# Ordering the ScalarE side of the PNA pass after the own-feature products, before its PSUM staging of gathered rows

A Trainium2 kernel in raw Bass, reviewed for correctness before it was run.

## The reference

~~~python
import numpy as np
import jax
import jax.numpy as jnp
def _softmax(x, axis=-1):
    return jax.nn.softmax(x, axis=axis)
def _gelu(x):
    return jax.nn.gelu(x, approximate=True)
def _silu(x):
    return jax.nn.silu(x)
def _sigmoid(x):
    return jax.nn.sigmoid(x)
def _layernorm(x, axis=-1, eps=1e-05):
    m = jnp.mean(x, axis=axis, keepdims=True)
    v = jnp.var(x, axis=axis, keepdims=True)
    return (x - m) / jnp.sqrt(v + eps)
def _scatter_add(tgt, idx, src, axis=0):
    return tgt.at[idx].add(src)
def _segment_sum(src, seg, n):
    return jax.ops.segment_sum(src, seg, n)
kernel_name = 'mk_gnn_preln_d4_gnn_r32_5c0426'
def setup_inputs(seed: int=0):
    np.random.seed(seed)
    _w = jnp.asarray
    def _rec_inputs():
        import jax
        import jax.numpy as jnp
        _gk = jax.random.key(seed)
        x = -0.000202 + 1 * jax.random.normal(jax.random.fold_in(_gk, 1), (3125, 128), jnp.float32)
        src = jax.random.randint(jax.random.fold_in(_gk, 2), (100000,), 0, 3125, jnp.int32)
        dst = jax.random.randint(jax.random.fold_in(_gk, 3), (100000,), 0, 3125, jnp.int32)
        _o = jnp.argsort(dst, stable=True)
        src = src[_o]
        dst = dst[_o]
        return (x, src, dst)
    x, src, dst = _rec_inputs()
    def _L0_gnn_setup():
        import jax, jax.numpy as jnp
        import numpy as np
        N_NODES = 50000
        N_EDGES = 25000
        D_IN = 128
        D_OUT = 128
        key = jax.random.key(seed)
        k1, k2, k3, k4, k5 = jax.random.split(key, 5)
        feature = jax.random.normal(k1, (N_NODES, D_IN), dtype=jnp.float32)
        W = jax.random.normal(k2, (D_OUT, D_IN), dtype=jnp.float32) * (1.0 / np.sqrt(D_IN))
        b = jax.random.normal(k3, (D_OUT,), dtype=jnp.float32) * 0.01
        src = jax.random.randint(k4, (N_EDGES,), 0, N_NODES, dtype=jnp.int32)
        dst = jax.random.randint(k5, (N_EDGES,), 0, N_NODES, dtype=jnp.int32)
        return {'feature': feature, 'W': W, 'b': b, 'src': src, 'dst': dst}
    _L0_gnn_all = _L0_gnn_setup()
    _L0_gnn_in = {k: v for k, v in _L0_gnn_all.items() if k in ('W', 'b')}
    del _L0_gnn_all
    def _L1_gnn_setup():
        import jax, jax.numpy as jnp
        import numpy as np
        NEG_SLOPE = 0.2
        EPS = 1e-16
        N_NODES = 3125
        N_EDGES = 50000
        D = 128
        H = 4
        C = 32
        L = 3
        def _gat_layer(h, src, dst, Ws, Wd, a_s, a_d, bias):
            N = h.shape[0]
            xs = (h @ Ws).reshape(N, H, C)
            xd = (h @ Wd).reshape(N, H, C)
            alpha_s = jnp.sum(xs * a_s, axis=-1)
            alpha_d = jnp.sum(xd * a_d, axis=-1)
            e = alpha_s[src] + alpha_d[dst]
            e = jax.nn.leaky_relu(e, NEG_SLOPE)
            emax = jax.ops.segment_max(e, dst, num_segments=N)
            ex = jnp.exp(e - emax[dst])
            denom = jax.ops.segment_sum(ex, dst, num_segments=N)
            alpha = ex / (denom[dst] + EPS)
            msg = xs[src] * alpha[:, :, None]
            out = jax.ops.segment_sum(msg, dst, num_segments=N)
            return out.reshape(N, H * C) + bias
        key = jax.random.key(seed)
        ks = jax.random.split(key, 7)
        x = jax.random.normal(ks[0], (N_NODES, D), dtype=jnp.float32)
        edge_index = jax.random.randint(ks[1], (2, N_EDGES), 0, N_NODES, dtype=jnp.int32)
        scale = 1.0 / np.sqrt(D)
        Ws = jax.random.normal(ks[2], (L, D, H * C), dtype=jnp.float32) * scale
        Wd = jax.random.normal(ks[3], (L, D, H * C), dtype=jnp.float32) * scale
        att_s = jax.random.normal(ks[4], (L, H, C), dtype=jnp.float32) * scale
        att_d = jax.random.normal(ks[5], (L, H, C), dtype=jnp.float32) * scale
        b = jnp.zeros((L, H * C), dtype=jnp.float32)
        return {'x': x, 'edge_index': edge_index, 'Ws': Ws, 'Wd': Wd, 'att_s': att_s, 'att_d': att_d, 'b': b}
    _L1_gnn_all = _L1_gnn_setup()
    _L1_gnn_in = {k: v for k, v in _L1_gnn_all.items() if k in ('Ws', 'Wd', 'att_s', 'att_d', 'b')}
    del _L1_gnn_all
    def _L2_gnn_setup():
        import jax, jax.numpy as jnp
        import numpy as np
        N, E, D, O = (50000, 25000, 128, 128)
        DELTA = 2.5
        BN_EPS = 1e-05
        key = jax.random.key(seed)
        ks = jax.random.split(key, 8)
        node_feat = jax.random.normal(ks[0], (N, D), dtype=jnp.float32)
        edge_index = jax.random.randint(ks[1], (2, E), 0, N, dtype=jnp.int64)
        M_w = jax.random.normal(ks[2], (D, 2 * D), dtype=jnp.float32) * (1.0 / np.sqrt(2 * D))
        M_b = jnp.zeros((D,), dtype=jnp.float32)
        U_in = (4 * 3 + 1) * D
        U_w = jax.random.normal(ks[3], (O, U_in), dtype=jnp.float32) * (1.0 / np.sqrt(U_in))
        U_b = jnp.zeros((O,), dtype=jnp.float32)
        bn_gamma = jnp.ones((O,), dtype=jnp.float32)
        bn_beta = jnp.zeros((O,), dtype=jnp.float32)
        return {'node_feat': node_feat, 'edge_index': edge_index, 'M_w': M_w, 'M_b': M_b, 'U_w': U_w, 'U_b': U_b, 'bn_gamma': bn_gamma, 'bn_beta': bn_beta}
    _L2_gnn_all = _L2_gnn_setup()
    _L2_gnn_in = {k: v for k, v in _L2_gnn_all.items() if k in ('M_w', 'M_b', 'U_w', 'U_b', 'bn_gamma', 'bn_beta')}
    del _L2_gnn_all
    def _L3_gnn_setup():
        import jax, jax.numpy as jnp
        import numpy as np
        N_NODES = 3125
        N_EDGES = 50000
        D = 128
        def sage_conv_mean(x, src, dst, W_neigh, W_root, b, num_nodes):
            msg = x[src]
            agg = jax.ops.segment_sum(msg, dst, num_segments=num_nodes)
            deg = jax.ops.segment_sum(jnp.ones((src.shape[0],), x.dtype), dst, num_segments=num_nodes)
            agg = agg / jnp.maximum(deg, 1.0)[:, None]
            return agg @ W_neigh + x @ W_root + b
        key = jax.random.key(seed)
        ks = jax.random.split(key, 7)
        s = 1.0 / np.sqrt(D)
        return {'x': jax.random.normal(ks[0], (N_NODES, D), jnp.float32), 'edge_index': jax.random.randint(ks[1], (2, N_EDGES), 0, N_NODES, jnp.int32), 'W1_neigh': jax.random.normal(ks[2], (D, D), jnp.float32) * s, 'W1_root': jax.random.normal(ks[3], (D, D), jnp.float32) * s, 'b1': jnp.zeros((D,), jnp.float32), 'W2_neigh': jax.random.normal(ks[4], (D, D), jnp.float32) * s, 'W2_root': jax.random.normal(ks[5], (D, D), jnp.float32) * s, 'b2': jnp.zeros((D,), jnp.float32)}
    _L3_gnn_all = _L3_gnn_setup()
    _L3_gnn_in = {k: v for k, v in _L3_gnn_all.items() if k in ('W1_neigh', 'W1_root', 'b1', 'W2_neigh', 'W2_root', 'b2')}
    del _L3_gnn_all
    return {'x': x, 'src': src, 'dst': dst, 'L0_gnn_W': _L0_gnn_in['W'], 'L0_gnn_b': _L0_gnn_in['b'], 'L1_gnn_Ws': _L1_gnn_in['Ws'], 'L1_gnn_Wd': _L1_gnn_in['Wd'], 'L1_gnn_att_s': _L1_gnn_in['att_s'], 'L1_gnn_att_d': _L1_gnn_in['att_d'], 'L1_gnn_b': _L1_gnn_in['b'], 'L2_gnn_M_w': _L2_gnn_in['M_w'], 'L2_gnn_M_b': _L2_gnn_in['M_b'], 'L2_gnn_U_w': _L2_gnn_in['U_w'], 'L2_gnn_U_b': _L2_gnn_in['U_b'], 'L2_gnn_bn_gamma': _L2_gnn_in['bn_gamma'], 'L2_gnn_bn_beta': _L2_gnn_in['bn_beta'], 'L3_gnn_W1_neigh': _L3_gnn_in['W1_neigh'], 'L3_gnn_W1_root': _L3_gnn_in['W1_root'], 'L3_gnn_b1': _L3_gnn_in['b1'], 'L3_gnn_W2_neigh': _L3_gnn_in['W2_neigh'], 'L3_gnn_W2_root': _L3_gnn_in['W2_root'], 'L3_gnn_b2': _L3_gnn_in['b2']}
def reference(x, src, dst, L0_gnn_W, L0_gnn_b, L1_gnn_Ws, L1_gnn_Wd, L1_gnn_att_s, L1_gnn_att_d, L1_gnn_b, L2_gnn_M_w, L2_gnn_M_b, L2_gnn_U_w, L2_gnn_U_b, L2_gnn_bn_gamma, L2_gnn_bn_beta, L3_gnn_W1_neigh, L3_gnn_W1_root, L3_gnn_b1, L3_gnn_W2_neigh, L3_gnn_W2_root, L3_gnn_b2):
    import jax
    import jax.numpy as jnp
    def _L0_gnn_ref(feature, W, b, src, dst):
        import jax, jax.numpy as jnp
        import numpy as np
        N_NODES = 50000
        N_EDGES = 25000
        D_IN = 128
        D_OUT = 128
        n = feature.shape[0]
        agg = jax.ops.segment_sum(feature[src], dst, num_segments=n)
        deg = jax.ops.segment_sum(jnp.ones_like(dst, dtype=feature.dtype), dst, num_segments=n)
        mean_h = agg / jnp.maximum(deg, 1.0)[:, None]
        h = jnp.where(deg[:, None] > 0, mean_h, feature)
        return jax.nn.relu(h @ W.T + b)
    def _L1_gnn_ref(x, edge_index, Ws, Wd, att_s, att_d, b):
        import jax, jax.numpy as jnp
        import numpy as np
        NEG_SLOPE = 0.2
        EPS = 1e-16
        N_NODES = 3125
        N_EDGES = 50000
        D = 128
        H = 4
        C = 32
        L = 3
        def _gat_layer(h, src, dst, Ws, Wd, a_s, a_d, bias):
            N = h.shape[0]
            xs = (h @ Ws).reshape(N, H, C)
            xd = (h @ Wd).reshape(N, H, C)
            alpha_s = jnp.sum(xs * a_s, axis=-1)
            alpha_d = jnp.sum(xd * a_d, axis=-1)
            e = alpha_s[src] + alpha_d[dst]
            e = jax.nn.leaky_relu(e, NEG_SLOPE)
            emax = jax.ops.segment_max(e, dst, num_segments=N)
            ex = jnp.exp(e - emax[dst])
            denom = jax.ops.segment_sum(ex, dst, num_segments=N)
            alpha = ex / (denom[dst] + EPS)
            msg = xs[src] * alpha[:, :, None]
            out = jax.ops.segment_sum(msg, dst, num_segments=N)
            return out.reshape(N, H * C) + bias
        src = edge_index[0]
        dst = edge_index[1]
        h = x
        for i in range(L):
            h = _gat_layer(h, src, dst, Ws[i], Wd[i], att_s[i], att_d[i], b[i])
            if i < L - 1:
                h = jax.nn.relu(h)
        return h
    def _L2_gnn_ref(node_feat, edge_index, M_w, M_b, U_w, U_b, bn_gamma, bn_beta):
        import jax, jax.numpy as jnp
        import numpy as np
        N, E, D, O = (50000, 25000, 128, 128)
        DELTA = 2.5
        BN_EPS = 1e-05
        src, dst = (edge_index[0], edge_index[1])
        n = node_feat.shape[0]
        f = jnp.concatenate([node_feat[src], node_feat[dst]], axis=-1)
        msg = f @ M_w.T + M_b
        deg = jax.ops.segment_sum(jnp.ones((msg.shape[0],), msg.dtype), dst, num_segments=n)
        denom = jnp.maximum(deg, 1.0)[:, None]
        ssum = jax.ops.segment_sum(msg, dst, num_segments=n)
        mean = ssum / denom
        has_edge = (deg > 0)[:, None]
        mx = jnp.where(has_edge, jax.ops.segment_max(msg, dst, num_segments=n), 0.0)
        mn = jnp.where(has_edge, jax.ops.segment_min(msg, dst, num_segments=n), 0.0)
        sq_mean = jax.ops.segment_sum(msg * msg, dst, num_segments=n) / denom
        var = jnp.maximum(sq_mean - mean * mean, 0.0)
        std = jnp.sqrt(var + 1e-30)
        h = jnp.concatenate([mean, mx, mn, std], axis=1)
        logd = jnp.log(deg + 1.0)
        amp = (logd / DELTA)[:, None]
        att = (DELTA / (logd + 1e-30))[:, None]
        h = jnp.concatenate([h, h * amp, h * att], axis=1)
        h = jnp.concatenate([node_feat, h], axis=-1) @ U_w.T + U_b
        h = h * jnp.asarray(1.0 / np.sqrt(n), h.dtype)
        mu = jnp.mean(h, axis=0)
        v = jnp.mean((h - mu) ** 2, axis=0)
        h = (h - mu) * jax.lax.rsqrt(v + BN_EPS) * bn_gamma + bn_beta
        return h
    def _L3_gnn_ref(x, edge_index, W1_neigh, W1_root, b1, W2_neigh, W2_root, b2):
        import jax, jax.numpy as jnp
        import numpy as np
        N_NODES = 3125
        N_EDGES = 50000
        D = 128
        def sage_conv_mean(x, src, dst, W_neigh, W_root, b, num_nodes):
            msg = x[src]
            agg = jax.ops.segment_sum(msg, dst, num_segments=num_nodes)
            deg = jax.ops.segment_sum(jnp.ones((src.shape[0],), x.dtype), dst, num_segments=num_nodes)
            agg = agg / jnp.maximum(deg, 1.0)[:, None]
            return agg @ W_neigh + x @ W_root + b
        src, dst = (edge_index[0], edge_index[1])
        n = x.shape[0]
        h = sage_conv_mean(x, src, dst, W1_neigh, W1_root, b1, n)
        h = jax.nn.relu(h)
        h = sage_conv_mean(h, src, dst, W2_neigh, W2_root, b2, n)
        return h
    edge_index = jnp.stack([src, dst])
    h = jnp.maximum(_layernorm(x, axis=-1), 0.0)
    x = x + _L0_gnn_ref(h, L0_gnn_W, L0_gnn_b, src, dst)
    h = jnp.maximum(_layernorm(x, axis=-1), 0.0)
    x = x + _L1_gnn_ref(h, edge_index, L1_gnn_Ws, L1_gnn_Wd, L1_gnn_att_s, L1_gnn_att_d, L1_gnn_b)
    h = jnp.maximum(_layernorm(x, axis=-1), 0.0)
    x = x + _L2_gnn_ref(h, edge_index, L2_gnn_M_w, L2_gnn_M_b, L2_gnn_U_w, L2_gnn_U_b, L2_gnn_bn_gamma, L2_gnn_bn_beta)
    h = jnp.maximum(_layernorm(x, axis=-1), 0.0)
    x = x + _L3_gnn_ref(h, edge_index, L3_gnn_W1_neigh, L3_gnn_W1_root, L3_gnn_b1, L3_gnn_W2_neigh, L3_gnn_W2_root, L3_gnn_b2)
    return x
_drawn_inputs = setup_inputs
def setup_inputs(seed=0):
    import zlib
    import numpy as np
    out = dict(_drawn_inputs(seed))
    spreads = {'L1_gnn_b': (0.0, 0.1),
     'L2_gnn_M_b': (0.0, 0.8),
     'L2_gnn_U_b': (0.0, 0.8),
     'L2_gnn_bn_gamma': (1.0, 0.2),
     'L2_gnn_bn_beta': (0.0, 0.1),
     'L3_gnn_b1': (0.0, 0.1),
     'L3_gnn_b2': (0.0, 0.1)}
    factors = {'L0_gnn_b': 8.0, 'L1_gnn_Wd': 8.0, 'L1_gnn_att_s': 7.516, 'L1_gnn_att_d': 8.0}
    for name, (base, spread) in spreads.items():
        noise = np.random.default_rng([zlib.crc32(name.encode()), seed]).standard_normal(out[name].shape)
        drawn = base * np.exp(spread * noise) if base else spread * noise
        out[name] = jnp.asarray(drawn.astype(out[name].dtype))
    for name, factor in factors.items():
        out[name] = (out[name] * factor).astype(out[name].dtype)
    return out
~~~

## The kernel before

This version failed with a data race:

~~~text
PsumBankConflict: PSUM bank conflict (core 0): Activation WRITE(psY0) and the earlier PE WRITE(psY0) both use PSUM bank 2, partitions 0-31, and nothing orders them: the earlier instruction is PE instruction #14851 and engine Activation is only synchronized with PE instructions through #14842. Two engines may not access one 2048-byte PSUM bank within the same 32-partition quadrant at the same time, reads included and whether or not their bytes overlap (here partitions 0-127 on PE and 0-127 on Activation): the bank is one single-ported RAM per partition and the hardware does not arbitrate. On trn2 the NEFF runs to completion and NRT reports TRAINIUM_NC_ERROR_TYPE_PSUM_COLLISION (NRT_EXEC_COMPLETED_WITH_ERR, code 1004), a colliding read can return corrupted data and a colliding Activation or DVE write is mostly dropped; measured for every pairing of a PE write, an Activation read or write and a DVE read or write in one block, clean across quadrants and across banks. Order the two with a semaphore wait, or put them on different banks. (neuron-cc's scheduler fences such pairs, in a pass concourse does not run; Tile serializes the accesses to each PSUM bank.)
Prior Instruction I-14156 :  PE Matmult wait:S[own_rdy]>=7 out=[dt.float32@psY0_set:[[512, 128], [1, 128]]] in=[dt.float32@wT_set+384:[[2048, 128], [1, 128]], dt.float32@hT_set+1024:[[3200, 128], [1, 128]]] start_tensor_calc=True stop_tensor_calc=True tile_size=(128, 128) tile_position=(0, 0)  update:S[own_ps]++1
[cut]
~~~

Parts that the change does not touch are left out, as marked.

~~~python
from contextlib import ExitStack
import concourse.bass as bass
from concourse import mybir
ALU = mybir.AluOpType
ACT = mybir.ActivationFunctionType
F32 = mybir.dt.float32
BF16 = mybir.dt.bfloat16
F16 = mybir.dt.float16
I32 = mybir.dt.int32
P = 128
D = 128
H = 4
C = D // H
HC = C + 1
GATW = H * HC
BIG = 1.5e38
NEG_SLOPE, GAT_EPS = 0.2, 1e-16
LN_EPS, BN_EPS, STD_EPS, PNA_DELTA = 1e-5, 1e-5, 1e-30, 2.5
GAT, PNA = "gat", "pna"
KINDS = [GAT, GAT, GAT, PNA]
SLOTS = 4
BT = 5
GAT_SMALL = 19
ROWS_SLOTS = 2
G, W = 512, 16
GJ = G // P
HOTS = 4
CONVS = 4
STATES = 6
DENSE_T = 32
class Pass:
    def __init__(self, number, kind, lane, before):
        self.number, self.kind = number, kind
        self.steps = 7 if kind == PNA else 14
        self.by_pe = {GAT: 1, PNA: 0}[kind]
        self.hots = 5
        self.by_dma = self.steps - self.by_pe
# ... lines 38 to 40 left out
        self.step_w = self.table_w
        self.state_w = {PNA: 4 * D, GAT: GATW + H}[kind]
        self.group_updates = {GAT: self.steps + 1, PNA: 2 * self.steps}[kind]
        self.updates = self.groups * self.group_updates
        b = before
# ... lines 46 to 60 left out
def build(nc, x, src, dst, W0, b0, Ws, Wd, att_s, att_d, gat_b, M_w, M_b, U_w, U_b, gamma, beta,
          W1n, W1r, b1, W2n, W2r, b2, out):
    N, E = x.shape[0], src.shape[0]
    NT = 25
    NN = P * NT
    NB = NT // BT
    TAIL = N - (NT - 1) * P
    MID = N // 2
    LANE = 784
    EP = P * LANE
    LAST_LANE = E - (P - 1) * LANE
# ... lines 72 to 74 left out
    CP = nC // 2
    nS = nC + nT - 1
    STEPS = -(-nS // STATES) * STATES
    QW = NT * W
    DUMP = nT + 4
    LAST_PAIR = E - (CP - 1) * 2 * G
    LATE = 96
# ... lines 82 to 84 left out
    NBK = len(blocks)
    TPB = DENSE_T * W // P
# ... lines 87 to 91 left out
    TW = max(p.table_w for p in passes)
    GMAX = max(NT * (2 * TW + D), max(SLOTS * p.steps * p.step_w for p in passes))
    RMAX = max(ROWS_SLOTS * p.steps * p.state_w for p in passes)
    with ExitStack() as ctx:
        def sb(name, shape, dt=F32):
            return ctx.enter_context(nc.sbuf_tensor(name, shape, dt))
        def ps(name, shape):
            return ctx.enter_context(nc.psum_tensor(name, shape, F32))
        def sem(name):
            return ctx.enter_context(nc.semaphore(name))
        table_d = {w: nc.dram_tensor(f"table{w}", (NN, w), F32).ap() for w in {p.table_w for p in passes}}
        rows_d = {w: nc.dram_tensor(f"rows{w}", (EP, w), F32).ap() for w in {p.state_w for p in passes}}
        start_ad_d = nc.dram_tensor("start_ad", (EP + NN, H), F32).ap()
        pe_src_d = nc.dram_tensor("pe_src_d", (LANE // 14 * P,), F16).ap()
        edge_d = nc.dram_tensor("edge_d", (nC, 3 * G), F16).ap()
        A_d = nc.dram_tensor("A_d", (DUMP + STEPS, P, QW), F32).ap()
        SIDE = GMAX + RMAX
        SIDE_W = max(LANE * H, NT * (GATW + H))
        TAB = SIDE + SIDE_W
        TAB_W = NT * 3 * TW // 2
        ROOT = TAB + TAB_W
        ABUF = DENSE_T * QW
        U = 2 * ABUF
        MB = U + NT * D
        BIGW = max(ROOT + NT * D, MB + 2 * DENSE_T * W)
# ... lines 117 to 170 left out
        Z = sb("Z", [P, 4 * D])
# ... lines 172 to 228 left out
        PS = LANE // 14
# ... lines 230 to 292 left out
        distant = sem("distant")
        own_ps, own_rdy = sem("own_ps"), sem("own_rdy")
        fetched, fetched_rdy = sem("fetched"), sem("fetched_rdy")
        hi_rdy, rest_rdy, mid_rdy, split_rdy = sem("hi_rdy"), sem("rest_rdy"), sem("mid_rdy"), sem("split_rdy")
# ... lines 297 to 456 left out
            pool.iota(node_id[:], [[P, NT]], base=0, channel_multiplier=1,
                      allow_small_or_imprecise_dtypes=True).then_inc(const_rdy, 1)
            pool.iota(iota_q, [[1, QW]], base=1, channel_multiplier=0,
                      allow_small_or_imprecise_dtypes=True).then_inc(const_rdy, 1)
            pool.iota(iota_l, [[1, P]], base=0, channel_multiplier=0,
                      allow_small_or_imprecise_dtypes=True).then_inc(const_rdy, 1)
            pool.wait_ge(c_rdy, 1)
            pool.wait_ge(edge_out, 16)
            for k in range(4):
                pool.indirect_dma_start(out=edge_t[:, k, :, :].rearrange("p f e -> p (f e)"), out_offset=None, in_=edge_d,
                                        in_offset=bass.IndirectOffsetOnAxis(ap=c_i[:, k:k + 1], axis=0)
                                        ).then_inc(edge_t_in, 16)
            for p in passes:
                g = p.number
                if p.kind == GAT:
                    if g:
                        pool.wait_ge(ad_in, 16 * g)
                    else:
                        pool.wait_ge(zero_in, 16)
                        pool.wait_ge(index_rdy, 2)
                    for t in range(NT):
                        pool.wait_ge(y_rdy, 2 * NT * p.number + 2 * (t + 1))
                        pool.indirect_dma_start(out=start_ad_d, out_offset=bass.IndirectOffsetOnAxis(
                            ap=start_i[:, t:t + 1], axis=0), in_=ytab(p)[:, t, GATW + H:GATW + 2 * H],
                            in_offset=None).then_inc(ad_scattered, 16)
                pool.wait_ge(table_out, 16 * NB * (p.number + 1))
                table = table_d[p.table_w]
                if p.kind == GAT:
                    pool.indirect_dma_start(out=ad_first[:, 0:p.table_w], out_offset=None, in_=table,
                                            in_offset=bass.IndirectOffsetOnAxis(ap=dfirst_i[:, 0:1], axis=0)
                                            ).then_inc(ad_first_in, 16)
                    pool.wait_ge(ad_scattered, 16 * NT * (g + 1))
                if p.by_pe:
                    pool.wait_ge(split_rdy, p.splits0 + 5)
                def gather(rnd):
                    for s in range(SLOTS):
                        pool.wait_ge(src_rdy, rnd * SLOTS + (p.groups0 + s + 1))
                        if type(rnd) is not int:
                            pool.sem_inc(gate, 1)
                        if type(rnd) is not int or rnd > 0:
                            pool.wait_ge(updated, p.updated(rnd - 1, s))
                            if type(rnd) is not int:
                                pool.sem_inc(gate, 1)
                        rows = gathered_rows(p, s)
                        for k in range(p.by_dma):
                            pool.indirect_dma_start(
                                out=rows[:, k, 0:p.table_w], out_offset=None, in_=table,
                                in_offset=bass.IndirectOffsetOnAxis(ap=src_win[:, s, k:k + 1], axis=0)
                            ).then_inc(gathered[s], 16)
                gather(0)
                with pool.Fori(1, p.rounds, 1) as rnd:
                    gather(rnd)
                for r in range(ROWS_SLOTS):
                    pool.wait_ge(rows_out[r], p.rows0 + p.groups // ROWS_SLOTS * 16)
                pool.wait_ge(laneT_ps, p.number + 1)
                for t in range(NT):
                    pool.indirect_dma_start(out=ends(p)[:, t, :], out_offset=None, in_=rows_d[p.state_w],
                                            in_offset=bass.IndirectOffsetOnAxis(ap=end_i[:, t:t + 1], axis=0)
                                            ).then_inc(ends_in[t // BT], 16)
        @block.scalar
        def _(act):
            def deviations(n):
                for b in range(NB):
                    at = slice(BT * b, BT * (b + 1))
                    act.wait_ge(var_rdy, NB * n + b + 1)
                    nc.scalar.activation(rstd[:, at], mv[:, at, 1], ACT.Sqrt, bias=eps[:, 0:1]).then_inc(std_rdy, 1)
            def normalize(n):
                for b in range(NB):
                    act.wait_ge(norm_rdy, NB * n + b + 1)
                    for t in range(BT * b, BT * (b + 1)):
                        ins = nc.scalar.activation(u[:, t, :], xt[:, t, :], ACT.Relu, bias=shift[:, t:t + 1],
                                                   scale=rstd[:, t:t + 1])
                    ins.then_inc(u_rdy, 1)
            def keep_hT(stage):
                for b in range(7):
                    k = min(4, NT - 4 * b)
                    act.wait_ge(hT_ps, 7 * stage + b + 1)
                    nc.scalar.activation(hT[:, 4 * b:4 * b + k, :],
                                         psT[b % 2][:, 0:k * P].rearrange("f (t n) -> f t n", n=P),
                                         ACT.Relu).then_inc(hT_rdy, 1)
            def sums_out(m, b):
                at = NBK * m + b
                n = blocks[b][1] * W
                act.wait_ge(dense_ps, at + 1)
                if at >= 2:
                    act.wait_ge(node_out_ps, NT * ((at - 2) // NBK) + tiles((at - 2) % NBK)[-1] + 1)
                nc.scalar.copy(mb[at % 2][:, 0:n], psT[at % 2][:, 0:n]).then_inc(mb_rdy, 1)
            for to, frm in loads:
                act.dma_start(to, frm).then_inc(w_in, 16)
            act.wait_ge(part_rdy, 1)
            nc.scalar.copy(edge_s[:, :, 0, :], part_i[0].rearrange("p (a e) -> p a e", a=2)).then_inc(edge_rdy, 1)
            act.wait_ge(part_rdy, 2)
            nc.scalar.copy(edge_s[:, :, 2, :], part_i[3].rearrange("p (a e) -> p a e", a=2)).then_inc(edge_rdy, 1)
            deviations(0)
            normalize(0)
            for k in range(4):
                act.wait_ge(loT_ps, k + 1)
                nc.scalar.copy(loT[:, :, k * P:(k + 1) * P, :],
                               psT[1][:].rearrange("p (j t) -> p j t", j=GJ).unsqueeze(3).broadcast_to([P, GJ, P, 2])
                               ).then_inc(loT_rdy, 1)
            act.wait_ge(qT_rdy, 4)
            for t in range(STEPS + 1):
                if t < STEPS:
                    if t >= 4:
                        act.wait_ge(hot_s, t - 3)
                    nc.scalar.activation(dist[:, t % 4, :], iota_q, ACT.Square, bias=qT[:, GJ - 1, t:t + 1],
                                         scale=-1.0).then_inc(hot_d, 1)
                if t >= 1:
                    v = t - 1
                    act.wait_ge(hot_d, v + 1)
                    if v >= HOTS:
                        act.wait_ge(conv_ps, v - HOTS + 1)
                    nc.scalar.activation(hot_q[:, v % HOTS, GJ - 1, :], dist[:, v % 4, :], ACT.Relu, bias=1.0,
                                         scale=-1.0).then_inc(hot_s, 1)
            keep_hT(0)
            for b in range(NBK):
                sums_out(0, b)
            act.wait_ge(deg_rdy, 1)
            nc.scalar.activation(amp[:], deg[:], ACT.Ln, bias=1.0).then_inc(ln_rdy, 1)
            deviations(1)
            act.wait_ge(dense_ps, NBK)
            normalize(1)
            for p in passes:
                g = p.number
                keep_hT(p.number + 1)
                for b in range(6 if p.by_pe else 0):
                    w = p.table_w
                    if b < 5:
                        act.wait_ge(y_rdy, 2 * NT * p.number + 10 * (b + 1))
                        nc.scalar.copy(table_s[:, 5 * b:5 * b + 5, 0, 0:w], ytab(p)[:, 5 * b:5 * b + 5, :]).then_inc(hi_rdy, 1)
                    if b >= 1:
                        act.wait_ge(rest_rdy, p.splits0 + b)
                        nc.scalar.copy(table_s[:, 5 * b - 5:5 * b, 1, 0:w], rest[:, 5 * b - 5:5 * b, 0:w]).then_inc(mid_rdy, 1)
                def window(rnd, s):
                    at = bass.ds(rnd * (SLOTS * p.steps) + s * p.steps, p.steps)
                    z = s % SLOTS
                    nc.scalar.copy(src_win[:, z, 0:p.steps], src_i[:, at]).then_inc(src_rdy, 1)
                    nc.scalar.copy(keep_win[:, z, :, 0:p.steps], keep[:, :, at]).then_inc(keep_rdy, 1)
                def fetch(rnd, s, final=False):
                    if not p.by_pe or final and s == SLOTS:
                        return
                    act.wait_ge(fetched, rnd * SLOTS + (p.pe_groups0 + s + 1))
                    z = s % SLOTS
                    if type(rnd) is not int or rnd > 0 or s >= SLOTS:
                        act.wait_ge(updated, p.updated(rnd - 1, s))
                    rows = gathered_rows(p, z)
                    for k in range(p.by_pe):
                        ins = nc.scalar.copy(rows[:, p.by_dma + k, 0:p.table_w],
                                             psY[k][:, 0:p.table_w])
                    ins.then_inc(fetched_rdy, 1)
                def one_hots(rnd, s):
                    act.wait_ge(src_bc_in[s % 2], rnd * 32 + (p.src_bc0 + s // 2 * 16 + 16))
                    n = p.by_pe * P
                    for b in range(NB + 1):
                        if b < NB:
                            for t in range(BT * b, BT * (b + 1)):
                                ins = nc.scalar.activation(is_src[:, t, P:P + n], src_bc[:, s % 2, 0:n], ACT.Square,
                                                           bias=node_c[:, t:t + 1], scale=-1.0)
                            ins.then_inc(distant, 1)
                        if b:
                            act.wait_ge(distant, rnd * (NB * SLOTS) + (p.hots0 + NB * s + b))
                            at = slice(BT * (b - 1), BT * b)
                            nc.scalar.activation(is_src[:, at, 0:n], is_src[:, at, P:P + n], ACT.Relu,
                                                 bias=1.0, scale=-1.0).then_inc(is_src_rdy, 1)
                def group(rnd, s, final):
                    if not (final and s >= SLOTS - 2):
                        if type(rnd) is not int or rnd > 0 or s >= 2:
                            act.wait_ge(gathered[(s - 2) % SLOTS], p.gathered(rnd if s >= 2 else rnd - 1))
                            act.wait_ge(updated, p.updated(rnd, s - 2))
                        window(rnd, s + 2)
                    if p.kind == GAT:
                        act.wait_ge(small, rnd * (GAT_SMALL * SLOTS) + (p.small0 + GAT_SMALL * s + 16))
                        nc.scalar.activation(cw_p, d_b[:], ACT.Exp).then_inc(exp_rdy, 1)
                        fetch(rnd, s + 1, final)
                        if not (final and s >= SLOTS - 2):
                            one_hots(rnd, s + 2)
                    else:
                        rows = gathered_rows(p, s)
                        act.wait_ge(gathered[s], p.gathered(rnd))
                        for k in range(p.steps):
                            if type(rnd) is not int or rnd > 0 or s:
                                act.wait_ge(updated, rnd * (SLOTS * p.group_updates)
                                            + (p.steps0 + (s - 1) * p.group_updates + 2 * (k + 1)))
                            nc.scalar.activation(psR[k][:, 0:D], rows[:, k, :], ACT.Square)
                            nc.scalar.copy(psR[k][:, D:2 * D], rows[:, k, :])
                            nc.scalar.mul(psR[k][:, 2 * D:3 * D], rows[:, k, :], -1.0).then_inc(sq_rdy, 1)
                if p.number:
                    act.wait_ge(updated, p.steps0 - 1)
                else:
                    act.wait_ge(src_in, 64)
                    act.wait_ge(lanes_rdy, 2)
                window(0, 0)
                window(0, 1)
                if p.by_pe:
                    act.wait_ge(split_rdy, p.splits0 + 5)
                    act.wait_ge(table_out, 16 * NB * (p.number + 1))
                    one_hots(0, 0)
                    act.wait_ge(ad_scattered, 16 * NT * (g + 1))
                    fetch(0, 0)
                    one_hots(0, 1)
                for s in range(SLOTS):
                    group(0, s, False)
                with act.Fori(1, p.rounds - 1, 1) as rnd:
                    for s in range(SLOTS):
                        group(rnd, s, False)
                for s in range(SLOTS):
                    group(p.rounds - 1, s, True)
                if p.kind == GAT:
                    act.wait_ge(laneE_in, g + 1)
                    nc.scalar.activation(lane_e[:], lane_e[:], ACT.Exp).then_inc(laneE_rdy, 1)
                    for b in range(NB):
                        at = slice(BT * b, BT * (b + 1))
                        act.wait_ge(ga_in, NB * g + b + 1)
                        nc.scalar.activation(sm[:, 1, at, :], sm[:, 1, at, :], ACT.Exp).then_inc(ga_rdy, 1)
                    if g == 2:
                        deviations(2)
                        normalize(2)
                else:
                    for t in range(NT):
                        if t % BT == 0:
                            at = slice(t, t + BT)
                            act.wait_ge(sd_in, t // BT + 1)
                            nc.scalar.activation(ends(p)[:, at, 0:D], ends(p)[:, at, 0:D], ACT.Sqrt,
                                                 bias=eps[:, 1:2]).then_inc(sd_rdy, 1)
                        act.wait_ge(aggT_ps, t + 1)
                        if t >= 2:
                            act.wait_ge(pna_ps, t - 1)
                        nc.scalar.copy(aggT[:, t % 2, :], psT[t % 2][:]).then_inc(aggT_rdy, 1)
                    for b in range(NB):
                        at = slice(BT * b, BT * (b + 1))
                        act.wait_ge(bn_dev, b + 1)
                        nc.scalar.activation(root[:, at, :], hbn[:, at, :], ACT.Square).then_inc(bn_sq_in, 1)
                    act.wait_ge(bn_var, 1)
                    nc.scalar.activation(bn[:, 2, :], bn[:, 1, :], ACT.Sqrt, bias=eps[:, 0:1]).then_inc(bn_std, 1)
                    deviations(3)
                    normalize(3)
            keep_hT(5)
            for b in range(NBK + 2):
                if b < NBK:
                    sums_out(1, b)
                if b >= 2:
                    v = b - 2
                    k = len(tiles(v))
                    act.wait_ge(h1T_ps, v + 1)
                    nc.scalar.copy(hT[:, TPB * v:TPB * v + k, :],
                                   [psL, psZ][v % 2][:, 0:k * P].rearrange("f (t n) -> f t n", n=P)).then_inc(h1T_rdy, 1)
            for b in range(NBK):
                sums_out(2, b)
        @block.tensor
        def _(pe):
            def to_features(stage):
                for b in range(7):
                    if b >= 2:
                        pe.wait_ge(hT_rdy, 7 * stage + b - 1)
                    pe.wait_ge(u_rdy, NB * stage + min(4 * b + 3, NT - 1) // BT + 1)
                    for t in range(4 * b, min(4 * b + 4, NT)):
                        ins = nc.tensor.transpose(psT[b % 2][:, (t % 4) * P:(t % 4 + 1) * P], u[:, t, :], ident[:])
                    ins.then_inc(hT_ps, 1)
            def neighbour_sums(m, b, rows):
                at = NBK * m + b
                n = blocks[b][1]
                pe.wait_ge(a_in[(at + 1) % 2], 16 * (at // 2 + 1))
                if at >= 2:
                    pe.wait_ge(mb_rdy, at - 1)
                for s in range(NT):
                    ins = nc.tensor.matmul(psT[at % 2][:, 0:n * W].rearrange("f (b w) -> f b w", w=W), rows[:, s, :],
                                           abuf[(at + 1) % 2][:, 0:n, W * s:W * s + W], start=(s == 0), stop=(s == NT - 1))
                ins.then_inc(dense_ps, 1)
            def node_outputs(m, b):
                at = NBK * m + b
                neigh, own = dense_weights(m)
                pe.wait_ge(mb_rdy, at + 1)
                for t in tiles(b):
                    i = NT * m + t
                    if i >= 2:
                        pe.wait_ge(node_out, i - 1)
                    k = t - TPB * b
                    nc.tensor.matmul(psY[i % 2][:, 0:D], mb[at % 2][:, k * P:(k + 1) * P], neigh, start=True, stop=True)
                    nc.tensor.matmul(psY[i % 2][:, D:2 * D], hT[:, t, :], own, start=True, stop=True).then_inc(node_out_ps, 1)
            pe.wait_ge(const_rdy, 9)
            pe.wait_ge(marks_rdy, 1)
            for a in range(2):
                ins = nc.tensor.matmul(psH[:], ones[0:CP, :], marks[0:CP, a, :], start=(a == 0), stop=(a == 1))
            ins.then_inc(mark_ps, 1)
            pe.wait_ge(chunk_rdy, 1)
            for k in range(4):
                ins = nc.tensor.matmul(psS[:, k:k + 1], chunk1[:, k * P:(k + 1) * P], ident[:, 0:1], start=True, stop=True)
            ins.then_inc(chunk_ps, 1)
            pe.wait_ge(w_in, 16 * len(loads))
            for b in range(4):
                if b >= 2:
                    pe.wait_ge(wT_rdy, b - 1)
                for k in range(4):
                    ins = nc.tensor.transpose(psT[b % 2][:, k * P:(k + 1) * P], w_raw[:, 4 * b + k, :], ident[:])
                ins.then_inc(wT_ps, 1)
            pe.wait_ge(wT_rdy, 4)
            pe.wait_ge(edge_t_in, 64)
            for k in range(4):
                pe.wait_ge(q_rdy, k + 1)
                if k:
                    pe.wait_ge(qT_rdy, k)
                for j in range(GJ):
                    ins = nc.tensor.matmul(psT[0][:, j * P:(j + 1) * P], q_t[:, k, j * P:(j + 1) * P], ident_h[:],
                                           start=True, stop=True)
                ins.then_inc(qT_ps, 1)
                if k:
                    pe.wait_ge(loT_rdy, k)
                for j in range(GJ):
                    ins = nc.tensor.matmul(psT[1][:, j * P:(j + 1) * P], edge_t[:, k, 2, j * P:(j + 1) * P], ident_h[:],
                                           start=True, stop=True)
                ins.then_inc(loT_ps, 1)
            for t in range(STEPS):
                pe.wait_ge(hot_v, t + 1)
                if t >= CONVS:
                    pe.wait_ge(state_rdy, t - CONVS + 1)
                for j in range(GJ):
                    if j == GJ - 1:
                        pe.wait_ge(hot_s, t + 1)
                    ins = nc.tensor.matmul(psC[t % CONVS][:, 0:QW], hot_l[:, t % HOTS, j, :], hot_q[:, t % HOTS, j, :],
                                           start=(j == 0), stop=(j == GJ - 1))
                ins.then_inc(conv_ps, 1)
            pe.wait_ge(state_rdy, STEPS)
            to_features(0)
            pe.wait_ge(dl_rdy, 1)
            nc.tensor.transpose(psH[:, 0:P], dlast[:, 0, :], ident[:]).then_inc(dl_ps, 1)
            pe.wait_ge(pe_cols, 1)
            nc.tensor.transpose(psS[0:PS, 0:P], lane_x[:, 0, 0:PS], ident[:]).then_inc(pe_src_ps, 1)
            pe.wait_ge(pe_src_rdy, 1)
            pe.wait_ge(hT_rdy, 7)
            for b in range(NBK + 1):
                if b < NBK:
                    neighbour_sums(0, b, u)
                    n = blocks[b][1] * W
                    pe.wait_ge(red_rdy, b + 1)
                    if b:
                        pe.wait_ge(deg_used, b)
                    nc.tensor.matmul(psL[:, 0:n], ones[:], reds[b % 2][:, 0:n], start=True, stop=True)
                    for t in tiles(b):
                        k = t - TPB * b
                        ins = nc.tensor.matmul(psS[:, 32 + t:33 + t], reds[b % 2][:, k * P:(k + 1) * P], ones[:, 0:1],
                                               start=True, stop=True)
                    ins.then_inc(deg_ps, 1)
                if b:
                    node_outputs(0, b - 1)
            pe.wait_ge(deg_rdy, 1)
            nc.tensor.matmul(psS[:, 64:64 + NT], before[:], deg[:], start=True, stop=True)
            nc.tensor.matmul(psS[:, 96:96 + NT], ones[:], deg[:], start=True, stop=True).then_inc(total_ps, 1)
            pe.wait_ge(pick_rdy, NBK)
            for t in range(NT):
                ins = nc.tensor.matmul(psH[:, t:t + 1], pick_t(t), ones[:, 0:1], start=True, stop=True)
            ins.then_inc(cross_ps, 1)
            pe.wait_ge(node_out, NT)
            for p in passes:
                g = p.number
                to_features(p.number + 1)
                w = w_att[:, g, :] if p.kind == GAT else wT[:, 1:3, :].rearrange("p a d -> p (a d)")
                for t in range(NT):
                    pe.wait_ge(hT_rdy, 7 * (p.number + 1) + t // 4 + 1)
                    if t >= 2:
                        pe.wait_ge(y_rdy, 2 * NT * p.number + 2 * (t - 1))
                    nc.tensor.matmul(psY[t % 2][:, 0:w.shape[1]], hT[:, t, :], w, start=True, stop=True).then_inc(y_ps, 1)
                def fetch(rnd):
                    for s in range(SLOTS):
                        for k in range(p.by_pe):
                            if type(rnd) is not int or rnd > 0 or s > 0:
                                if k == 0:
                                    pe.wait_ge(fetched_rdy, rnd * SLOTS + (p.pe_groups0 + s))
                            for t in range(NT):
                                if k == 0:
                                    pe.wait_ge(is_src_rdy, rnd * (p.hots * SLOTS)
                                               + (p.hots0 + p.hots * s + t * p.hots // NT + 1))
                                for c in range(3):
                                    ins = nc.tensor.matmul(psY[k][:, 0:p.table_w], is_src[:, t, k * P:(k + 1) * P],
                                                           table_s[:, t, c, 0:p.table_w],
                                                           start=(t == 0 and c == 0), stop=(t == NT - 1 and c == 2))
                        ins.then_inc(fetched, 1)
                pe.wait_ge(y_rdy, 2 * NT * (p.number + 1))
                if p.kind == PNA:
                    for t in range(NT):
                        if t >= 2:
                            pe.wait_ge(own_rdy, t - 1)
                        nc.tensor.matmul(psY[t % 2][:, 0:D], hT[:, t, :], wT[:, 3, :], start=True, stop=True).then_inc(own_ps, 1)
                    pe.wait_ge(own_rdy, NT)
                if p.by_pe:
                    pe.wait_ge(split_rdy, p.splits0 + 5)
                    fetch(0)
                    with pe.Fori(1, p.rounds, 1) as rnd:
                        fetch(rnd)
                parts = {GAT: 3, PNA: 4}[p.kind]
                if p.kind == GAT:
                    pe.wait_ge(laneL_rdy, 3 * (g + 1))
                else:
                    pe.wait_ge(updated, p.updated(p.rounds - 1, SLOTS - 1))
                for k in range(parts):
                    frm = lane_x[:, k, :] if p.kind == GAT else state_rows(p, 1)[:, p.steps - 1, k * D:(k + 1) * D]
                    ins = nc.tensor.transpose(psL[:, k * P:(k + 1) * P], frm, ident[:])
                ins.then_inc(laneT_ps, 1)
                pe.wait_ge(laneS_rdy, p.number + 1)
                for k in range(parts):
                    ins = nc.tensor.transpose(psZ[:, k * P:(k + 1) * P], lane_s[:, k, :], ident[:])
                ins.then_inc(laneZ_ps, 1)
                pe.wait_ge(Z_rdy, p.number + 1)
                for t in range(NT):
                    if t >= 2:
                        pe.wait_ge(node_rdy, NT * p.number + t - 1)
                    nc.tensor.matmul(psY[t % 2][:, 0:p.state_w], pick_t(t), Z[:, 0:p.state_w],
                                     start=True, stop=True).then_inc(node_ps, 1)
                if p.kind == PNA:
                    pe.wait_ge(node_rdy, NT * (p.number + 1))
                    def node_sum(t):
# ... lines 867 to 923 left out
        def _(dve):
# ... lines 925 to 1165 left out
            for p in passes:
# ... lines 1167 to 1171 left out
                def split(b):
# ... lines 1173 to 1177 left out
                    if p.by_pe and b >= 2:
                        at = slice(5 * b - 10, 5 * b - 5)
                        dve.wait_ge(mid_rdy, p.splits0 + b - 1)
                        v.tensor_tensor(table_s[:, at, 2, 0:w], rest[:, at, 0:w], table_s[:, at, 1, 0:w],
                                        ALU.subtract).then_inc(split_rdy, 1)
                if p.kind == PNA:
                    dve.wait_ge(hT_ps, 7 * (p.number + 2))
                for t in range(NT):
# ... lines 1186 to 1207 left out
                if p.kind == GAT and g == 2:
                    link(v.tensor_tensor(xt[:], xt[:], over_tiles(rowb[:, BG + g, :], NT), ALU.add))
                if p.kind == PNA:
                    dve.wait_ge(y_rdy, 2 * NT * (p.number + 1))
                    link(v.tensor_tensor(root[:], root[:], over_feats(has[:]), ALU.mult))
                    link(v.tensor_tensor(xt[:], xt[:], over_tiles(rowb[:, BBET, :], NT), ALU.add))
                    for t in range(NT):
                        dve.wait_ge(own_ps, t + 1)
                        v.tensor_tensor(hbn[:, t, :], psY[t % 2][:, 0:D], rowb[:, BU, :], ALU.add).then_inc(own_rdy, 1)
                    dve.wait_ge(own_rdy, NT)
                if p.number:
                    for r in range(ROWS_SLOTS):
# ... lines 1220 to 1387 left out
                for b in range(NB + 2):
                    if b < NB:
                        node_states(b)
                    if 1 <= b <= NB:
                        layer_out(b - 1)
                        if p.kind == GAT and g == 2:
                            moments(b - 1)
                if p.kind == PNA:
                    for t in range(NT):
                        dve.wait_ge(pna_ps, t + 1)
# ... lines 1398 to 1417 left out
                if p.kind == GAT and g == 2:
                    scales(2)
                if p.kind == PNA:
                    scales(3)
            dve.wait_ge(u_rdy, NB * 6)
# ... lines 1423 to 1428 left out
_INS = ["x", "src", "dst", "L0_gnn_W", "L0_gnn_b", "L1_gnn_Ws", "L1_gnn_Wd", "L1_gnn_att_s", "L1_gnn_att_d", "L1_gnn_b",
        "L2_gnn_M_w", "L2_gnn_M_b", "L2_gnn_U_w", "L2_gnn_U_b", "L2_gnn_bn_gamma", "L2_gnn_bn_beta",
        "L3_gnn_W1_neigh", "L3_gnn_W1_root", "L3_gnn_b1", "L3_gnn_W2_neigh", "L3_gnn_W2_root", "L3_gnn_b2"]
def kernel(**inputs):
# ... lines 1433 to 1438 left out
    for name in _INS:
        a = _np.ascontiguousarray(inputs[name])
        arrays[f"in_{name}_dram"] = a
        args.append(nc.dram_tensor(f"in_{name}_dram", a.shape, _mybir.dt.from_np(a.dtype), kind="ExternalInput").ap())
    x = inputs["x"]
    args.append(nc.dram_tensor("out_0_dram", tuple(x.shape), _mybir.dt.float32, kind="ExternalOutput").ap())
# ... lines 1445 to 1448 left out
~~~

## The change

In the PNA pass, ScalarE writes each gathered row's square, copy and negation into the PSUM banks `psR[k]`, from which VectorE folds the running sums and maxima. Those banks include `psY`, where TensorE puts the node's own product (`hT` times `wT[:, 3, :]`) for VectorE to move into `hbn` with the bias. The change makes ScalarE wait until all 25 own products have been taken out of `psY` before its first PNA group. The two uses of the banks then follow one another, while the index windows are still prepared early.

~~~diff
--- before.py
+++ after.py
@@ -653,8 +653,10 @@
                     one_hots(0, 0)
                     act.wait_ge(ad_scattered, 16 * NT * (g + 1))
                     fetch(0, 0)
                     one_hots(0, 1)
+                if p.kind == PNA:
+                    act.wait_ge(own_rdy, NT)
                 for s in range(SLOTS):
                     group(0, s, False)
                 with act.Fori(1, p.rounds - 1, 1) as rnd:
                     for s in range(SLOTS):
~~~

## The check

The check is the build for the chip, then a run in the instruction-level simulator with its race detector on. The run must end, and the outputs must be finite and agree with the reference within bounds. The ways it can end:

A. it passes
B. a data race: two accesses to the same memory (SBUF, PSUM or DRAM) that nothing orders, a PSUM bank conflict among them
C. a semaphore race: a wait that different increments can meet, or an increment or clear that is not ordered with a wait and can change what the wait sees
D. deadlock or hang: instructions wait on each other for ever, whether the build finds the cycle, the simulator stops, or the run times out
E. NaN or inf turns up in an output or on the way
F. wrong values: finite, but they differ from the reference by more than the check allows
G. a read of memory that was never written or still holds another tile's data, or an access out of bounds
H. the build refuses the kernel: no space, an operand or instruction that the hardware rules do not allow, or a check of the builder such as low-precision accumulation
I. the chip stops the program with an error

## The review, before the run

**The reported conflict.** PE writes `psY[t % 2][:, 0:D]` for `t` = 0..24 and increments `own_ps`. DVE waits `own_ps >= t + 1`, reads `psY` into `hbn` and increments `own_rdy`. ACT now waits `own_rdy >= NT` (25) before `group(0, 0, False)`. Only DVE increments `own_rdy`, once per tile, in the one PNA pass, so 25 is the final count and no other set of increments can meet it. The 25th increment follows `own_ps >= 25`, which covers PE's `t` = 24. Both PE's writes and DVE's reads of `psY0` and `psY1` are therefore ordered before the first `Square`.

The message fits this. The matmul waiting on `own_rdy>=7` is `t` = 8, number 14851, so `t` = 0 is 14843. ACT was synchronized through 14842, the last `y_ps` matmul, by way of `table_out` and `gathered[0]`. The 25 own matmuls were exactly the gap.

**Other banks ACT may write as `psR`.** The list is not shown.
- `psT`: ACT itself read it last in `keep_hT(4)`, after `hT_ps` 35, which is PE's last transpose of that stage. Safe: the wait on `own_rdy` covers those reads too, since PE waits for `hT_rdy` 35 before the own products.
- `psL`, `psZ` and the old `psY` node results: PE wrote them and DVE read them in pass 2. ACT's `normalize(2)` waits `norm_rdy`, which should follow DVE's `layer_out`. Safe on the visible order.
- `psH`, `psS`: set-up results from before the passes, and in `psH` also `cw_p` of the GAT passes. Probably dead, but their readers are not shown.

**Reuse within the pass.** A group makes 2 × 7 = 14 updates. Before rewriting `psR[k]`, ACT waits for the previous group's `2 * (k + 1)` updates, in every round including the register loop. Only round 0, slot 0 lacks that wait, and the new line covers it. LANE = 784 gives 112 groups, or 28 rounds of 4: round 0, 26 in the loop, one final. `sq_rdy` sits on the last of three ACT writes to a bank, so it covers the first two.

**After the groups.** PE waits `updated` for the last group before it transposes into `psL`. That chain runs from the ACT write through `sq_rdy` and the DVE read. Later uses of `psZ`, `psY` and `psT` follow on the same PE queue. Safe.

**Deadlock.** ACT reaches the new wait after `window(0, 0)` and `window(0, 1)`. The own loop needs only PE and DVE: `y_rdy`, `own_ps`, `own_rdy`. The only work newly held behind the wait is `window(0, 2)` and later. Those feed Pool's gathers for slots 2 and 3, and the own loop reads neither. The previous run already had both engines inside that loop, so its prerequisites are met. No cycle.

**SBUF.** `src_win` and `keep_win` keep their waits. `hT` stays intact through the own products, because the next `keep_hT` is stage 5. `root` overlaps the region of `u` by the offsets shown, and DVE waits `hT_ps` 35 first.

**Shapes and numerics.** `psR[k]` uses 3 × 128 = 384 fp32 of a 512-word bank. ACT writes 4-byte words, which the Trainium skill's "PSUM — Partial Sum Buffer" page requires. Index 3 of `wT` is the node-feature block of `U_w`, after `W0` and the two halves of `M_w`. The wait changes no arithmetic.

**Least trust.** The place to doubt is `hbn`. It is written before the groups and must survive the gathers, the state rows and the 25 × 512-word `ends(p)`, whose placement is not shown. An overlap there could be fully ordered and still give wrong values. The PNA work after the first group also lies beyond the point where the previous run stopped. Nothing visible shows a fault in either.

Chances: A 0.70, B 0.10, C 0.02, D 0.03, E 0.02, F 0.09, G 0.02, H 0.01, I 0.01.

Forecast: A

## The result

The version passed the check.

## Why

The two versions differ only by `act.wait_ge(own_rdy, NT)` in the PNA pass. The first run stopped on an ACT write and a PE write to `psY0` that nothing ordered, and the second passed. So the missing order was on that bank, and this wait supplies it.

**What was exposed.** In the PNA pass PE writes `psY[t % 2][:, 0:D]` for 25 tiles. The reported matmul carries `wait:S[own_rdy]>=7`. The code waits `own_rdy` for `t - 1`, so that is `t` = 8, and 8 % 2 = 0 gives `psY0`. ACT's only PSUM writes in this pass go to `psR[k]`, so `psR` must include that bank.

Before the change, the first group's writes were held by `gathered[s]`. That chain reaches the table, and the own products are not part of it. Later groups wait on `updated` as well; DVE's group body is not printed, but if it follows the own-product loop, as the order of the printed lines suggests, they were covered already.

**Why the count closes it.** DVE waits `own_ps >= t + 1`, reads `psY[t % 2]` and adds one to `own_rdy`. In the printed lines only this loop, in the one PNA pass, raises `own_rdy`, so 25 is its last value. Reaching 25 means DVE has read tile 24, and it could read that only after PE wrote it. One wait therefore orders ACT after both engines.

**Slips that would have broken it (not run).**
- Waiting on `own_ps` at 25 would order all of PE's writes, but not all of DVE's reads. PE's tile 24 needs `own_rdy` only at 23, so DVE's reads of tiles 23 and 24, on `psY1` and `psY0`, could still meet ACT's writes.
- Waiting on `own_rdy` at 24 would leave tile 24 open on `psY0`: PE's write and DVE's read.
- Putting the wait before `keep_hT(p.number + 1)` would deadlock. In ACT's order the wait would stand first and `keep_hT` second. In PE's order the `y_ps` matmuls, which wait on `hT_rdy`, stand before the own products. ACT would wait for the own products, and PE would wait for the `hT_rdy` that ACT raises only in `keep_hT`.

**Why it does not deadlock as written.** The wait comes after `keep_hT`, `window(0, 0)` and `window(0, 1)`. The visible own loops use `y_rdy`, `own_ps` and `own_rdy`, none of which needs an ACT step behind the wait. `window(0, 2)` is delayed and feeds Pool's third gather slot, which the own loops never read.

**Reuse inside the pass.** Each group makes 2 * 7 = 14 updates, and ACT waits for the previous group's `2 * (k + 1)` before it writes `psR[k]` again. Only round 0, slot 0 skips that wait, and the new line stands just before it.

**What is not settled.** The `psR` list, the placement of `hbn` and DVE's group body are not printed. That `hbn` survives until it is used, and that DVE reads `psR[k]` within its two updates, follows from the pass and not from lines that can be read. The text of the ACT instruction in the conflict is cut, so which `k` it was is unknown.

## On a chip

The tool message describes the collision as a hardware error; the added order is a semaphore chain and does not depend on timing, so the code gives no reason to expect that collision on a chip. No chip run is shown. The Trainium skill's page "ScalarE: Activation LUTs" says that `Sqrt`, `Exp` and `Ln` are table approximations, with a loose generation budget for sqrt that should be measured.

## The review in hindsight

The forecast was right. The deciding step was to treat `own_rdy >= 25` as covering two engines: DVE's read of tile 24 comes before the 25th increment, and PE's write of tile 24 comes before that read. The search for a cycle then asked what was newly held behind the wait, found `window(0, 2)` and later, and checked that the own loop reads none of it.

One step was put too firmly. "The 25 own matmuls were exactly the gap" places tile 0 at 14843 by assuming one numbered instruction per trip. The message gives only two PE instruction numbers, 14842 and 14851. They fit that reading, since eight trips lie between tile 0 and tile 8, but the message does not prove it. The conclusion did not need it, because the wait value on the reported matmul already names the loop.

The doubt about `hbn` was fair with its placement left out. The matching outputs answer it for the simulator run.

## What to carry to other kernels

When a PSUM bank passes from one producer and consumer pair to a third engine, look for a wait on the consumer's last increment: it covers the producer's writes and the consumer's reads if the consumer waited for every one of those writes and the increment is on its last read of the bank, while the producer's own semaphore does not cover the consumer's last reads. Check the first trip of the new user separately, since waits on the previous group's progress are usually skipped there. After adding such a wait, list what it newly holds back on that engine and check that nothing before the awaited increment needs any of it.
